# A change to a kernel

A Trainium2 kernel in raw Bass. Each change is traced through the code before it is run; then its result is given, and at the end why.

## The inputs

From the reference program:

~~~python
kernel_name = 'mk_decoder_preln_d1_seqx_r4_af1ab0'
~~~

The reference program's inputs, by name, type and shape:

~~~text
x: float32 [2, 512, 1024]
ctx_4096: float32 [2, 1024, 1024]
L0_attn_w_qkv: float32 [1536, 1024]
L0_attn_b_qkv: float32 [1536]
L0_attn_w_o: float32 [1024, 1024]
L0_attn_b_o: float32 [1024]
L0_xattn_x1_scale: float32 [1]
L0_xattn_x1_zp: float32 [1]
L0_xattn_x2_scale: float32 [1]
L0_xattn_x2_zp: float32 [1]
L0_ffn_W_org: float32 [1024, 1024]
L0_ffn_lora_down: float32 [8, 1024, 64]
L0_ffn_lora_up: float32 [8, 64, 1024]
L0_ffn_lora_keys: float32 [8, 128]
L0_ffn_Wq: float32 [128, 1024]
~~~

## The kernel

This version passes the check below. Parts that the changes do not touch are left out, as marked.

~~~python
from contextlib import ExitStack
from concourse import mybir
F32 = mybir.dt.float32
F32R = mybir.dt.float32r
BF16 = mybir.dt.bfloat16
I32 = mybir.dt.int32
ALU = mybir.AluOpType
ACT = mybir.ActivationFunctionType
AX_X = mybir.AxisListType.X
P = 128
B, S, D = 2, 512, 1024
HD = 32
NH, NKV = 32, 8
GROUP = NH // NKV
NT = S // P
KD = D // P
VW = NKV * HD
NW = 512
# ... lines 19 to 24 left out
SCALE = HD ** -0.5
ROUTE_SCALE = 128 ** -0.5
MASKED = -1e20
HIGHEST = 3e38
RSQRT_SEED = float(0x5F3759DF)
# ... lines 30 to 36 stand in the diff
ROPE_SLOTS = 4
LATE_ROPES = 4
PROBT_SLOTS = 6
MAX_SLOTS = 8
GROUPS = B * NKV
UNITS = GROUPS * NT * GROUP
ROPES = B * (NKV + 2)
# ... lines 44 to 50 stand in the diff
        self.kts, self.width, self.per = kts, width, per
        self.first_piece = 0
    def piece(self, k):
        return self.first_piece + k // self.per
class Plan:
# ... lines 56 to 98 left out
        self.ropes = [("k", 0, 0), ("k", 0, 1)] + [("q", 0, g) for g in range(NKV)]
        self.ropes += [("k", 1, 0), ("k", 1, 1)] + [("q", 1, g) for g in range(NKV)]
        self.rope_no = {key: m for m, key in enumerate(self.ropes)}
        self.place()
        self.cut()
    def add(self, kind, b, nb, tiles, kts, width, per):
# ... lines 105 to 139 left out
    def place(self):
        self.w_slot, self.w_before, self.stage_slot, self.stage_before = [], [], [], []
        held, at, ring, raw_held = {}, 0, W_SLOTS, {}
        for p, piece in enumerate(self.pieces):
# ... lines 144 to 155 left out
            raw = p % stages if p < self.tail_piece else (p - self.tail_piece + STAGE_SLOTS) % stages
# ... lines 157 to 166 left out
        self.done = {}
# ... lines 168 to 379 left out
        if g.b and g.kind in ("k", "v", "q"):
            return self.past(j, ("tokens", 1, 1, NT - 1, 1), 1)
        return True
    def after(self, j, us):
        t = self.at[j] + us
        while j < len(self.at) - 1 and self.at[j] < t:
            j += 1
        return j
def count(engines, upto, engine):
    return sum(e == engine for e in engines[:upto + 1])
class Once:
    def __init__(self, engine):
        self.engine, self.seen = engine, {}
    def wait_ge(self, semaphore, value):
        if self.seen.get(semaphore.name, 0) < value:
# ... lines 395 to 401 stand in the diff
            return stack.enter_context(nc.sbuf_tensor(name, shape, dt))
        def bank(name):
            return stack.enter_context(nc.psum_tensor(name, [P, 512], F32))
        def sem(name):
            return stack.enter_context(nc.semaphore(name))
        act_t = [sb(f"act_t{i}", [P, 2, KD, S], F32R) for i in range(3)]
        NORM_T, ATTN_T, FFN_T, LORA_T = (0, 2), (1, 0), (1, 0), (2, 1)
        def quantised_t(b, k):
            return act_t[1][:, 0, k, :] if b == 0 else act_t[2][:, k // 4, 4 + k % 4, :]
        xres = sb("xres", [P, NT, D])
        xnorm = sb("xnorm", [P, 2, D])
        w_hi = sb("w_hi", [P, W_SLOTS, NW], F32R)
# ... lines 414 to 422 stand in the diff
        prob_t = prob_all[:, P_SLOTS:P_SLOTS + PROBT_SLOTS, :]
        x_second = prob_all[:, P_SLOTS + PROBT_SLOTS - NT * D // S:, :].rearrange("p (t a) c -> p t (a c)", t=NT)
        residual = [xres, prob_all[:, 0:NT * D // S, :].rearrange("p (t a) c -> p t (a c)", t=NT)]
        rope_sb = sb("rope_sb", [P, 2, S])
        ctx_sum = [rope_sb[:, nb, :] for nb in range(NN)]
        ctx_add = sb("ctx_add", [P, NW], F32R)
        neg_max = sb("neg_max", [P, MAX_SLOTS])
        row_sum = sb("row_sum", [P, 2, NT * GROUP])
        inv_sum = sb("inv_sum", [P, NT * GROUP])
        inv_wide = sb("inv_wide", [P, NT, GROUP, HD])
        attn = inv_wide[:, :, :, :].rearrange("p i h d -> p (i h d)")
        bias_qk = sb("bias_qk", [P, NKV + 2])
        bias_v = sb("bias_v", [P, VW])
# ... lines 436 to 442 stand in the diff
        quant_sb = sb("quant_sb", [P, 4])
        inv_scale = sb("inv_scale", [P, 4])
# ... lines 445 to 452 left out
        tok_sum = sb("tok_sum", [P, NT, KD])
        mean_t = sb("mean_t", [P, KD])
# ... lines 455 to 469 stand in the diff
        wq_raw = prob_all[:, 0:2, :].rearrange("p a c -> p (a c)")
        def slot_hi(p, a, b):
            low = plan.pieces[p]["kind"] == "cross" and plan.pieces[p]["nb"] == 1
            return w_spaces[plan.w_slot[p]][1 if low else 0][:, a:b]
        def slot_lo(p, a, b):
            return w_spaces[plan.w_slot[p]][1][:, a:b]
        def raw_of(p):
            return stage_spaces[plan.stage_slot[p]]
        def source_of(p):
            piece = plan.pieces[p]
            kind, b, nb, k = piece["kind"], piece["b"], piece["nb"], piece["k"]
            rows, cols = slice(k * P, (k + 1) * P), slice(nb * NW, (nb + 1) * NW)
            if kind == "q":
                return w_qk[nb, k]
            if kind == "k":
                return w_qk[NKV + nb, k]
            if kind == "v":
                return w_v[k]
            if kind == "down":
                return lora_down[rows, :]
            if kind == "cross":
                return ctx_kv[b, rows, cols]
# ... lines 492 to 510 stand in the diff
        t_score = sem("t_score")
        t_turned = sem("t_turned")
# ... lines 513 to 515 left out
        t_weigh = sem("t_weigh")
        t_ctx = sem("t_ctx")
# ... lines 518 to 525 stand in the diff
        a_inv = sem("a_inv")
        a_attn = sem("a_attn")
# ... lines 528 to 532 left out
        a_down = sem("a_down")
        a_route = sem("a_route")
# ... lines 535 to 542 stand in the diff
        v_attn = sem("v_attn")
        v_ln = sem("v_ln")
# ... lines 545 to 553 left out
        v_route = sem("v_route")
        g_ln = sem("g_ln")
# ... lines 556 to 561 stand in the diff
        g_attn = sem("g_attn")
        g_xbias = sem("g_xbias")
        kinds = [p["kind"] for p in plan.pieces]
        piece_on = []
        for p, kind in enumerate(kinds):
            if plan.on_vector(p):
                piece_on.append("vector")
# ... lines 569 to 601 left out
        def unit(u):
            return u // (NT * GROUP), u // GROUP % NT, u % GROUP
# ... lines 604 to 610 stand in the diff
                yield v // (NT * GROUP)
# ... lines 612 to 639 stand in the diff
                engine.dma_start(residual[b][:, t, :], x[b, t * P:(t + 1) * P, :]).then_inc(d_x[t], 16)
            def load_second(t):
                engine.dma_start(x_second[:, t, :], x[1, t * P:(t + 1) * P, :]).then_inc(d_xb[t], 16)
            def fetch(p):
# ... lines 644 to 646 left out
                elif plan.stage_slot[p] >= STAGE_SLOTS:
                    e.wait_ge(t_pv, GROUPS * NT)
                engine.dma_start(raw_of(p), source_of(p)).then_inc(d_stage[plan.stage_slot[p]], 16)
            def load_output_bias(b):
                if b:
                    e.wait_ge(t_xt, turned_no(3, 0, NT - 1, 1) + 1)
                engine.dma_start(xnorm[:, 0, :], b_o.to_broadcast([P, D])).then_inc(d_bo, 16)
            def swap(m):
                r = rope_space(m)
                e.wait_ge(g_rope, 2 * m + 2)
                if m > ROPES - LATE_ROPES:
                    e.wait_ge(g_add, m)
# ... lines 659 to 688 stand in the diff
            fetch(1)
            load_x(0, 1)
# ... lines 691 to 693 left out
            engine.dma_start(bias_v[:, :], b_v.to_broadcast([P, VW])).then_inc(d_bv, 16)
# ... lines 695 to 698 left out
            fetch(7)
            engine.dma_start(bias_qk[:, :], b_qk).then_inc(d_bqk, 16)
# ... lines 701 to 714 stand in the diff
                for m in swap_at.get(j, ()):
# ... lines 716 to 728 stand in the diff
                        e.wait_ge(*roped(m))
                    load_x(0, t)
                if (3, 0, NT - 1, 1) in at["tokens"].get(j - 2, ()):
                    load_output_bias(1)
                if j == first_unit + UNITS + 6:
                    e.wait_ge(t_pv, GROUPS * NT)
                    for t in range(NT):
                        load_x(1, t)
                for s in range(first, end):
                    g, n, k = plan.steps[s]
# ... lines 739 to 745 stand in the diff
                    e.wait_ge(d_out[t][nb], 32)
        def store(engine, e, b, t, nb):
# ... lines 748 to 752 left out
        def tensor_program(engine):
# ... lines 754 to 759 left out
            def turn_tokens(which, b, t, half):
                e.wait_ge(d_ident, 16)
                if which == 1:
                    e.wait_ge(a_norm, NT * b + t + 1)
                elif which == 2:
                    e.wait_ge(d_identb, 16)
# ... lines 766 to 782 left out
                src = xnorm[:, t % 2, :] if which > 1 else x_second[:, t, :] if b else xres[:, t, :]
                wide, unit_m = psum[:, :], ident_sb[:, :]
                if which == 2:
                    src, wide, unit_m = src.bitcast(BF16), psum[:, :].bitcast(BF16)[:, 0:4 * P], identb_sb[:, :]
                for c in range(4):
                    k = 4 * half + c
                    last = engine.transpose(wide[:, c * P:(c + 1) * P], src[:, k * P:(k + 1) * P], unit_m)
                last.then_inc(t_xt, 1)
                if not own:
                    misc_free.append((a_xt, turned_no(which, b, t, half) + 1) if which == 2 else
                                     (v_xt, low_no(which, b, t, half) + 1))
# ... lines 794 to 806 stand in the diff
                dst = probt_bank[u % 2]
                e.wait_ge(a_exp, u + 1)
# ... lines 809 to 812 left out
                for c in range(i + 1):
                    last = engine.transpose(dst[:, c * P:(c + 1) * P], prob[:, u % P_SLOTS, c * P:(c + 1) * P],
# ... lines 815 to 839 left out
            def multiply_keys():
                e.wait_ge(d_keys, 32)
# ... lines 842 to 863 left out
            def needs(g, n, k):
# ... lines 865 to 868 left out
                elif g.kind == "out":
                    e.wait_ge(g_attn, NKV * g.b + k + 1)
# ... lines 871 to 878 left out
            def operands(g, n, k, p):
# ... lines 880 to 886 left out
                if g.kind == "down":
                    src = act_t[FFN_T[g.b]]
                    return [(slot_hi(p, n * P, n * P + P), src[:, 0, k, :]), (slot_hi(p, n * P, n * P + P), src[:, 1, k, :]),
                            (slot_lo(p, n * P, n * P + P), src[:, 0, k, :])]
                src = act_t[{"v": NORM_T, "out": ATTN_T, "base": FFN_T, "up": LORA_T}[g.kind][g.b]]
                return [(src[:, 0, k, m], slot_hi(p, a, a + g.width)), (src[:, 0, k, m], slot_lo(p, a, a + g.width)),
                        (src[:, 1, k, m], slot_hi(p, a, a + g.width))]
            def step(s):
# ... lines 895 to 898 left out
                if g.kind == "k" and g.b == 0:
                    dst = score_bank[g.nb][:, n * P:(n + 1) * P]
                else:
                    no = plan.tile_no[g.kind, g.b, g.nb, n]
                    dst = dense_bank[no % 2][:, 0:g.width]
# ... lines 904 to 933 left out
        def scalar_program(engine):
            e = Once(engine)
            def make_high(p):
                raw, slot = raw_of(p), plan.stage_slot[p]
                nth = sum(plan.stage_slot[q] == slot for q in range(p + 1))
                e.wait_ge(d_stage[slot], 16 * nth)
                if kinds[p] == "cross":
                    e.wait_ge(v_const, 3)
                    engine.activation(raw, raw, ACT.Relu, bias=quant_sb[:, 3:4],
                                      scale=inv_scale[:, 2:3]).then_inc(a_hi, 1)
                    return
                wait_w_slot(e, p)
                engine.activation(slot_hi(p, 0, NW), raw, ACT.Copy).then_inc(a_hi, 1)
# ... lines 947 to 951 left out
            def normalise(which, b, t):
                src, dst = residual[b][:, t, :], xnorm[:, t % 2, :]
                e.wait_ge(g_norm, norm_no(which, b, t) + 1)
                if which == 1:
                    dst = src = x_second[:, t, :] if b else xres[:, t, :]
# ... lines 957 to 964 left out
                else:
                    e.wait_ge(g_add, ROPES)
                if which == 2:
                    engine.activation(dst, src, ACT.Relu, bias=ln_s[:, 4, t:t + 1],
                                      scale=ln_s[:, 2, t:t + 1]).then_inc(a_qx, 1)
                else:
                    engine.activation(dst, src, ACT.Identity, bias=ln_s[:, 4, t:t + 1],
                                      scale=ln_s[:, 2, t:t + 1]).then_inc(a_norm if which == 1 else a_third, 1)
            def add_bias(m):
                kind, b, nb = plan.ropes[m]
                src = dense_bank[plan.tile_no[kind, b, nb, 0] % 2] if m >= 2 else score_bank[m]
                c = nb if kind == "q" else NKV + nb
                e.wait_ge(*tile_whole(kind, b, nb, plan.by[kind, b, nb].tiles[-1]))
                e.wait_ge(d_bqk, 16)
                if m >= ROPE_SLOTS:
                    e.wait_ge(*roped(m - ROPE_SLOTS))
                if m >= ROPES - LATE_ROPES:
                    e.wait_ge(g_add, ROPES - LATE_ROPES)
# ... lines 983 to 999 stand in the diff
                e.wait_ge(v_max, u + 1)
                if gi >= 2:
                    e.wait_ge(v_inv, gi - 1)
                engine.activation(prob[:, u % P_SLOTS, 0:length], prob[:, u % P_SLOTS, 0:length], ACT.Exp,
                                  bias=neg_max[:, m:m + 1], scale=-1.0,
                                  accum_out=row_sum[:, gi % 2, col:col + 1]).then_inc(a_exp, 1)
            def take_out_turned(u):
                length = (unit(u)[1] + 1) * P
                e.wait_ge(t_turned, u + 1)
                if u >= PROBT_SLOTS:
                    e.wait_ge(t_pv, (u - PROBT_SLOTS) // GROUP + 1)
                engine.activation(prob_t[:, u % PROBT_SLOTS, 0:length], probt_bank[u % 2][:, 0:length],
                                  ACT.Copy).then_inc(a_probt, 1)
            def spread(gi):
# ... lines 1014 to 1016 left out
                engine.activation(inv_wide[:, :, :, :].rearrange("p i h d -> p (i h) d"),
                                  inv_sum[:, :].unsqueeze(2).to_broadcast([P, NT * GROUP, HD]),
                                  ACT.Copy).then_inc(a_wide, 1)
            def take_out_inverse(gi):
                e.wait_ge(t_inv, gi + 1)
                engine.activation(attn, misc_bank[:, :], ACT.Copy).then_inc(a_inv, 1)
            def attn_high(gi):
                b, g = divmod(gi, NKV)
                e.wait_ge(v_attn, gi + 1)
                engine.activation(act_t[ATTN_T[b]][:, 0, g, :], attn, ACT.Copy).then_inc(a_attn, 1)
            def tokens_high(which, b, t, half):
                e.wait_ge(t_xt, turned_no(which, b, t, half) + 1)
                psum = probt_bank[half] if own_banks(which, b) else misc_bank
                src = psum[:, :] if which != 2 else psum[:, :].bitcast(BF16)[:, 0:4 * P]
                engine.activation(tokens_dst(which, b, t, half)[0], src.rearrange("p (k c) -> p k c", k=4),
                                  ACT.Copy).then_inc(a_xt, 1)
# ... lines 1033 to 1039 left out
            def down_high(b, m):
# ... lines 1041 to 1043 left out
                engine.activation(act_t[LORA_T[b]][:, 0, m, :], dense_bank[no % 2][:, :], ACT.Copy,
                                  scale=coef_rows[:, m:m + 1]).then_inc(a_down, 1)
# ... lines 1046 to 1057 left out
            for j, (first, end) in enumerate(plan.slots):
                u = j - first_unit
                if j < NT - 1:
                    normalise(1, 0, j + 1)
                    for half in range(2):
                        tokens_high(1, 0, j + 1, half)
                for gi in ends_at(u, 5):
# ... lines 1065 to 1074 stand in the diff
                    exponentials(u)
                for halves in at["turn"].get(j, ()):
# ... lines 1077 to 1087 stand in the diff
                    if piece_on[p] == "scalar":
                        centre(p)
                for gi in ends_at(u, 2):
# ... lines 1091 to 1093 left out
                for b, t in at["third"].get(j, ()):
# ... lines 1095 to 1101 left out
        def wait_w_slot(e, p):
# ... lines 1103 to 1107 left out
            if plan.w_slot[p] >= W_SLOTS and not plan.w_before[p]:
                e.wait_ge(t_score, UNITS)
# ... lines 1110 to 1115 left out
        def vector_program(engine):
            e = Once(engine)
            done = {"ln": 0, "route": 0}
            def low_piece(p):
                e.wait_ge(a_hi, p + 1)
                engine.tensor_tensor(slot_lo(p, 0, NW), raw_of(p), slot_hi(p, 0, NW).bitcast(F32),
                                     ALU.subtract).then_inc(v_piece, 1)
            def round_off(p):
                e.wait_ge(a_hi, p + 1)
                engine.tensor_scalar(raw_of(p), raw_of(p), 255.0, ROUND, ALU.min, ALU.add).then_inc(v_round, 1)
            def centre(p):
                e.wait_ge(*rounded(p))
# ... lines 1128 to 1143 stand in the diff
                e.wait_ge(t_score, u + 1)
                e.wait_ge(d_mask, 16)
                if u >= P_SLOTS:
                    e.wait_ge(t_turned, u - P_SLOTS + 1)
                engine.tensor_tensor_reduce(prob[:, u % P_SLOTS, 0:length], score_bank[u % 2][:, 0:length],
                                            mask_sb[:, S - length:S], -1.0, HIGHEST, ALU.add, ALU.min,
                                            neg_max[:, m:m + 1]).then_inc(v_max, 1)
            def take_out_turned(u):
                length = (unit(u)[1] + 1) * P
                e.wait_ge(t_turned, u + 1)
                if u >= PROBT_SLOTS:
                    e.wait_ge(t_pv, (u - PROBT_SLOTS) // GROUP + 1)
                engine.tensor_copy(prob_t[:, u % PROBT_SLOTS, 0:length],
                                   probt_bank[u % 2][:, 0:length]).then_inc(v_probt, 1)
            def invert(gi):
                e.wait_ge(a_exp, last_unit(gi) + 1)
# ... lines 1160 to 1162 left out
            def scale_values(gi):
                e.wait_ge(a_inv, gi + 1)
                e.wait_ge(t_pv, NT * gi + NT)
                engine.tensor_tensor(attn, pv_bank[:, :], attn, ALU.mult).then_inc(v_attn, 1)
# ... lines 1167 to 1169 left out
            def wait_ln():
                e.wait_ge(v_ln, done["ln"])
            def norm_stats(which, b, t, half):
                src = residual[b][:, t, :]
                if (which, b) == (1, 0):
                    e.wait_ge(d_x[t], 16)
                elif which == 1:
                    src = x_second[:, t, :]
# ... lines 1178 to 1189 left out
            def tokens_low(which, b, t, half):
# ... lines 1191 to 1193 left out
                src = psum[:, :].rearrange("p (k c) -> p k c", k=4)
                hi, lo = tokens_dst(which, b, t, half)
                e.wait_ge(a_xt, turned_no(which, b, t, half) + 1)
                if which == 3:
                    if b:
                        e.wait_ge(v_route, 2)
                    engine.tensor_reduce(tok_sum[:, t, 4 * half:4 * half + 4], src, AX_X, ALU.add).then_inc(v_sums, 1)
                engine.tensor_tensor(lo, src, hi.bitcast(F32), ALU.subtract).then_inc(v_xt, 1)
            def quantise_second(b, t):
                tile = xnorm[:, t % 2, :]
                e.wait_ge(a_qx, NT * b + t + 1)
                engine.tensor_scalar(tile, tile, 255.0, ROUND, ALU.min, ALU.add).then_inc(v_qx, 1)
            def row_correction(b, t):
                e.wait_ge(a_q8, NT * b + t + 1)
                engine.tensor_scalar(row_corr[:, t:t + 1], row_corr[:, t:t + 1], shift_sum[:, 0:1], scale12[:, 2:3],
                                     ALU.add, ALU.mult).then_inc(v_rowc, 1)
            def take_out_context(b, nb):
# ... lines 1211 to 1214 left out
                else:
                    e.wait_ge(g_rope, 2 * ROPES)
                engine.tensor_scalar(ctx_sum[nb], misc_bank[:, :], scale12[:, 1:2], None, ALU.mult).then_inc(v_ctx, 1)
            def correct(b, t, nb):
                dst = residual[b][:, t, nb * NW:(nb + 1) * NW]
# ... lines 1220 to 1224 left out
            def take_out_tile(s):
                g, n, _ = plan.steps[s]
                src = dense_bank[plan.tile_no[g.kind, g.b, g.nb, n] % 2]
# ... lines 1228 to 1232 left out
                elif g.kind == "out":
                    dst = residual[g.b][:, n, cols]
                    e.wait_ge(g_xbias, NT * g.b + n + 1)
                    engine.tensor_tensor(dst, src[:, :], dst, ALU.add).then_inc(v_evac, 1)
                elif g.kind == "cross":
                    dst = residual[g.b][:, n, cols]
                    e.wait_ge(v_const, 7)
                    e.wait_ge(*evacuated("out", g.b, g.nb, n))
                    engine.scalar_tensor_tensor(dst, src[:, :], scale12[:, 0:1], dst, ALU.mult,
                                                ALU.add).then_inc(v_evac, 1)
                elif g.kind == "down":
                    hi, lo = act_t[LORA_T[g.b]][:, 0, n, :], act_t[LORA_T[g.b]][:, 1, n, :]
                    e.wait_ge(a_down, KR * g.b + n + 1)
                    engine.scalar_tensor_tensor(lo, src[:, :], coef_rows[:, n:n + 1], hi.bitcast(F32), ALU.mult,
                                                ALU.subtract).then_inc(v_evac, 1)
                else:
                    dst = residual[g.b][:, n, cols]
# ... lines 1250 to 1253 left out
                    engine.tensor_tensor(dst, src[:, :], dst, ALU.add).then_inc(v_evac, 1)
# ... lines 1255 to 1257 left out
            def wait_routed():
                e.wait_ge(v_route, done["route"])
# ... lines 1260 to 1282 left out
            def constants():
                e.wait_ge(d_quant, 16)
                engine.reciprocal(inv_scale[:, :], quant_sb[:, :]).then_inc(v_const, 1)
                engine.tensor_tensor(scale12[:, 0:1], quant_sb[:, 0:1], quant_sb[:, 2:3], ALU.mult).then_inc(v_const, 1)
                engine.tensor_scalar(shift[:, :], quant_sb[:, :], -1.0, HALF_RANGE, ALU.mult, ALU.add).then_inc(v_const, 1)
                e.wait_ge(v_const, 4)
                engine.tensor_scalar(scale12[:, 1:3], shift[:, 1:4:2], scale12[:, 0:1], None, ALU.mult).then_inc(v_const, 1)
                engine.tensor_scalar(shift_sum[:, :], shift[:, 1:2], float(KCTX * P), None, ALU.mult).then_inc(v_const, 2)
# ... lines 1291 to 1301 left out
            for j in range(len(plan.slots)):
# ... lines 1303 to 1309 left out
                if j == NT + 2:
                    e.wait_ge(t_keys, 1)
                    engine.tensor_copy(keys_d[:, :, :].rearrange("p k e -> p (k e)"), misc_bank[:, 0:KD * E]).then_inc(v_keys, 1)
                    constants()
                for which, b, t, half in at["tokens"].get(j, ()):
# ... lines 1315 to 1333 stand in the diff
                        route_softmax(g.b)
                        route_coefficients(g.b)
                for b, nb in at["context"].get(j, ()):
                    take_out_context(b, nb)
                for p in at["low"].get(j, ()):
                    if piece_on[p] == "vector":
                        low_piece(p)
                for p in at["round"].get(j, ()):
# ... lines 1342 to 1364 left out
        def gpsimd_program(engine):
            e = Once(engine)
            done = {"ln": 0}
            def rotate(m):
                r = rope_space(m)
                e.wait_ge(a_evac, m + 1)
                e.wait_ge(d_rope, 16)
                if m == ROPES - LATE_ROPES:
                    e.wait_ge(t_xt, turned_no(1, 1, NT - 1, 1) + 1)
                elif m > ROPES - LATE_ROPES:
                    e.wait_ge(d_swap[(m - 1) % 2], 32 * ((m - 1) // 2 + 1))
                engine.tensor_tensor(r["sin"], r["raw"], rope_sb[:, 1, :], ALU.mult).then_inc(g_rope, 1)
                engine.tensor_tensor(r["raw"], r["raw"], rope_sb[:, 0, :], ALU.mult).then_inc(g_rope, 1)
            def add_swapped(m):
                r = rope_space(m)
# ... lines 1380 to 1385 stand in the diff
            def wait_ln():
                e.wait_ge(g_ln, done["ln"])
            def norm_chain(which, b, t):
# ... lines 1389 to 1392 left out
                ln(engine.tensor_scalar(ve, var, EPS, None, ALU.add))
# ... lines 1394 to 1407 left out
                if which == 2:
                    ln(engine.tensor_scalar(tmp, mean, y, -1.0, ALU.mult, ALU.mult))
                    wait_ln()
                    engine.tensor_tensor(shift_by, tmp, quant_sb[:, 1:2], ALU.add).then_inc(g_norm, 1)
                else:
                    engine.tensor_scalar(shift_by, mean, y, -1.0, ALU.mult, ALU.mult).then_inc(g_norm, 1)
            def low_piece(p):
                e.wait_ge(a_hi, p + 1)
                engine.tensor_tensor(slot_lo(p, 0, NW), raw_of(p), slot_hi(p, 0, NW).bitcast(F32),
                                     ALU.subtract).then_inc(g_piece, 1)
            def round_off(p):
                e.wait_ge(a_hi, p + 1)
                engine.tensor_scalar(raw_of(p), raw_of(p), 255.0, ROUND, ALU.min, ALU.add).then_inc(g_round, 1)
            def add_context(p):
# ... lines 1422 to 1432 left out
                engine.tensor_tensor(ctx_add[:, :], first, slot_hi(p, 0, NW).bitcast(F32), ALU.add).then_inc(g_ctx, 1)
            def attn_low(gi):
                b, g = divmod(gi, NKV)
                dst = act_t[ATTN_T[b]]
                e.wait_ge(a_attn, gi + 1)
                engine.tensor_tensor(dst[:, 1, g, :], attn, dst[:, 0, g, :].bitcast(F32),
                                     ALU.subtract).then_inc(g_attn, 1)
            def add_output_bias(b, t):
                e.wait_ge(d_bo, 16 * (b + 1))
                e.wait_ge(d_x[t], 16 * (2 + b))
                engine.tensor_tensor(residual[b][:, t, :], residual[b][:, t, :], xnorm[:, 0, :],
                                     ALU.add).then_inc(g_xbias, 1)
# ... lines 1445 to 1451 left out
            for j in range(len(plan.slots)):
# ... lines 1453 to 1459 left out
                for p in at["low"].get(j, ()):
                    if piece_on[p] == "gpsimd":
                        low_piece(p)
                for p in at["add"].get(j, ()):
                    add_context(p)
                for p in at["round"].get(j, ()):
                    if round_on[p] == "gpsimd":
# ... lines 1467 to 1472 stand in the diff
                    add_output_bias(0, bias_at[j])
                    biased += 1
# ... lines 1475 to 1483 left out
def kernel(x, ctx_4096, L0_attn_w_qkv, L0_attn_b_qkv, L0_attn_w_o, L0_attn_b_o, L0_xattn_x1_scale,
# ... lines 1485 to 1491 left out
    rows = np.array([h * HD + 2 * j + part for first in firsts for part in range(2) for j in range(HD // 2)
# ... lines 1493 to 1496 left out
    b_qk = b_all[rows].reshape(NKV + 2, P).T
    b_v = b_all[D + VW:].reshape(1, VW)
    inv_freq = (1.0 / np.float32(10000.0) ** (np.arange(0, HD, 2, dtype=np.float32) / np.float32(HD))).astype(np.float32)
    angle = inv_freq[:, None] * np.arange(S, dtype=np.float32)[None, :]
    cos, sin = np.cos(angle), np.sin(angle)
    cos, sin = np.repeat(cos, GROUP, axis=0), np.repeat(sin, GROUP, axis=0)
    tables = [np.concatenate([cos, cos]), np.concatenate([sin, -sin])]
# ... lines 1504 to 1510 stand in the diff
        "w_org": np.asarray(L0_ffn_W_org).T,
        "lora_down": np.asarray(L0_ffn_lora_down).transpose(1, 0, 2).reshape(D, ER),
        "lora_up": np.asarray(L0_ffn_lora_up).reshape(ER, D),
        "keys": np.asarray(L0_ffn_lora_keys).T, "w_q": np.asarray(L0_ffn_Wq),
# ... lines 1515 to 1521 stand in the diff
    for name, a in arrays.items():
        feeds[f"in_{name}"] = np.ascontiguousarray(a)
        args.append(nc.dram_tensor(f"in_{name}", a.shape, mybir.dt.from_np(a.dtype), kind="ExternalInput").ap())
    args.append(nc.dram_tensor("out_y", (B, S, D), F32, kind="ExternalOutput").ap())
# ... lines 1526 to 1528 left out
~~~

## The check

Each version is built for the chip and then run in the instruction-level simulator with its race detector on. The run must end, and the outputs must be finite and agree with the reference within bounds. A version can fail by a data race, a semaphore race, a deadlock, NaN or inf, wrong values, a read of memory that it has not written, or a refusal by the build. The simulator fills memory that was never written with NaN and refuses most reads of bytes that still belong to an earlier tile. The race detector takes semaphore waits and drains, with what follows from them, as order. Queue order serves between TensorE's matmuls and transposes, except in the row-tile case below; on another engine it does not order a compute instruction's write after an earlier compute instruction's read, whatever the distance. It also counts as data races, when nothing orders them, two engines on one PSUM bank and 32-partition quadrant, reads included; two matmuls from different row tiles of one tiling mode into one bank and quadrant; and two Pool instructions in which different Q7 cores both read or both write the same 16 partitions, the cores being counted from each operand's start partition. A wait on an engine's compute instruction covers its earlier compute instructions. Most reads of SBUF or PSUM bytes last written under another tensor's name are refused, padding included.

## Change 1, to the kernel above

~~~diff
--- before.py
+++ after.py
@@ -30,7 +30,7 @@
 ROUND = 12582912.0
 HALF_RANGE = 128.0
 W_SLOTS = 8
-TAIL_W_SLOTS = 3
+TAIL_W_SLOTS = 5
 STAGE_SLOTS = 4
 TAIL_STAGE_SLOTS = 4
 P_SLOTS = 4
@@ -44,7 +44,6 @@
 ROUTE_OPS = 7
 WEIGH_AT = 4
 TERMS = 3
-SPLIT_LAG = 4
 class Gemm:
     def __init__(self, kind, b, nb, tiles, kts, width, per):
         self.kind, self.b, self.nb, self.tiles = kind, b, nb, tiles
@@ -395,7 +394,7 @@
             self.seen[semaphore.name] = value
             self.engine.wait_ge(semaphore, value)
 def decoder_layer(nc, x, ctx_kv, w_qk, w_v, b_qk, b_v, w_o, b_o, w_org, lora_down, lora_up, keys, w_q,
-                  quant, rope, ident, ident_b, mask_b, terms, out):
+                  quant, rope, ident, ident_b, mask_b, out):
     plan = Plan()
     with ExitStack() as stack:
         def sb(name, shape, dt=F32):
@@ -414,9 +413,7 @@
         w_lo = sb("w_lo", [P, W_SLOTS, NW], F32R)
         stage = sb("stage", [P, STAGE_SLOTS, NW])
         values_sb = sb("values_sb", [P, B, NT, VW])
-        q_stage = sb("q_stage", [TERMS * HD, NT, GROUP * P])
-        k_stage = sb("k_stage", [TERMS * HD, S])
-        q_stack = sb("q_stack", [P, NT, GROUP * P], F32R)
+        q_stack = sb("q_stack", [P, 2, GROUP, S], F32R)
         k_stack = sb("k_stack", [P, 2, S], F32R)
         prob_all = sb("prob_all", [P, P_SLOTS + PROBT_SLOTS, S])
         prob = prob_all[:, 0:P_SLOTS, :]
@@ -436,7 +433,6 @@
         ident_sb = sb("ident_sb", [P, P])
         identb_sb = sb("identb_sb", [P, P], BF16)
         mask_sb = sb("mask_sb", [P, S], BF16)
-        terms_sb = sb("terms_sb", [TERMS * HD, 4])
         ones_r = sb("ones_r", [P, 1], F32R)
         keys_sb = sb("keys_sb", [P, E])
         keys_d = sb("keys_d", [P, KD, E])
@@ -455,15 +451,15 @@
         soft = sb("soft", [P, 4])
         coef = sb("coef", [P, 2, E])
         coef_rows = sb("coef_rows", [P, KR])
-        rope_dram = nc.dram_tensor("rope_dram", [ROPES, P * S], F32, kind="Internal").ap()
+        rope_dram = nc.dram_tensor("rope_dram", [ROPES, TERMS, P, S], F32, kind="Internal").ap()
         score_bank = [bank("score0"), bank("score1")]
         probt_bank = [bank("probt0"), bank("probt1")]
         pv_bank = bank("pv")
         dense_bank = [bank("dense0"), bank("dense1")]
         misc_bank = bank("misc")
         w_spaces = [(w_hi[:, s, :], w_lo[:, s, :]) for s in range(W_SLOTS)]
-        w_spaces += [(q_stack[:, 0, :], q_stack[:, 1, :]), (q_stack[:, 2, :], q_stack[:, 3, :]),
-                     (k_stack[:, 0, :], k_stack[:, 1, :])]
+        w_spaces += [(q_stack[:, a, h, :], q_stack[:, a, h + 1, :]) for a in range(2) for h in (0, 2)]
+        w_spaces += [(k_stack[:, 0, :], k_stack[:, 1, :])]
         spare = values_sb[:, :, :, :].rearrange("p b t c -> p (b t c)")
         stage_spaces = [stage[:, s, :] for s in range(STAGE_SLOTS)]
         stage_spaces += [spare[:, s * NW:(s + 1) * NW] for s in range(TAIL_STAGE_SLOTS)]
@@ -492,19 +488,21 @@
             return {"out": w_o, "base": w_org, "up": lora_up}[kind][rows, cols]
         rope_tmp = xres[:, :, :].rearrange("p t (a c) -> p (t a) c", a=2)
         def rope_space(m):
+            high = act_t[ATTN_T[plan.ropes[m][1]]][:, m % 2, KD - 1 - m // 2 % 2, :]
             if m >= ROPES - LATE_ROPES:
-                return {"raw": rope_tmp[:, ROPE_SLOTS + 2 + m % 2, :], "sin": xnorm[:, 1, 0:S], "swap": xnorm[:, 1, S:2 * S]}
+                return {"raw": rope_tmp[:, ROPE_SLOTS + 2 + m % 2, :], "sin": xnorm[:, 1, 0:S], "swap": xnorm[:, 1, S:2 * S],
+                        "high": high}
             return {"raw": rope_tmp[:, m % ROPE_SLOTS, :], "sin": rope_tmp[:, ROPE_SLOTS + m % 2, :],
-                    "swap": rope_tmp[:, ROPE_SLOTS + 2 + m % 2, :]}
+                    "swap": rope_tmp[:, ROPE_SLOTS + 2 + m % 2, :], "high": high}
         d_x = [sem(f"d_x{t}") for t in range(NT)]
         d_xb = [sem(f"d_xb{t}") for t in range(NT)]
         d_stage = [sem(f"d_stage{s}") for s in range(len(stage_spaces))]
-        d_bqk, d_bv, d_bo, d_ident, d_rope, d_identb, d_mask, d_keys, d_quant, d_terms = (
-            sem(n) for n in ("d_bqk", "d_bv", "d_bo", "d_ident", "d_rope", "d_identb", "d_mask", "d_keys", "d_quant", "d_terms"))
+        d_bqk, d_bv, d_bo, d_ident, d_rope, d_identb, d_mask, d_keys, d_quant = (
+            sem(n) for n in ("d_bqk", "d_bv", "d_bo", "d_ident", "d_rope", "d_identb", "d_mask", "d_keys", "d_quant"))
         d_swap = [sem(f"d_swap{i}") for i in range(2)]
         d_roped = [sem(f"d_roped{i}") for i in range(ROPE_SLOTS)]
-        d_qstage = [sem(f"d_qstage{i}") for i in range(NT)]
-        d_kstage = sem("d_kstage")
+        d_qstack = [sem(f"d_qstack{i}") for i in range(2)]
+        d_kstack = [sem(f"d_kstack{i}") for i in range(2)]
         d_out = [[sem(f"d_out{t}_{nb}") for nb in range(NN)] for t in range(NT)]
         t_step = sem("t_step")
         t_xt = sem("t_xt")
@@ -518,8 +516,7 @@
         a_hi = sem("a_hi")
         a_piece = sem("a_piece")
         a_evac = sem("a_evac")
-        a_qhi = sem("a_qhi")
-        a_khi = sem("a_khi")
+        a_rhi = sem("a_rhi")
         a_exp = sem("a_exp")
         a_probt = sem("a_probt")
         a_wide = sem("a_wide")
@@ -535,8 +532,6 @@
         v_const = sem("v_const")
         v_round = sem("v_round")
         v_piece = sem("v_piece")
-        v_qlo = sem("v_qlo")
-        v_klo = sem("v_klo")
         v_max = sem("v_max")
         v_probt = sem("v_probt")
         v_inv = sem("v_inv")
@@ -556,6 +551,7 @@
         g_norm = sem("g_norm")
         g_rope = sem("g_rope")
         g_add = sem("g_add")
+        g_rlo = sem("g_rlo")
         g_piece = sem("g_piece")
         g_round = sem("g_round")
         g_ctx = sem("g_ctx")
@@ -604,7 +600,7 @@
         def last_unit(gi):
             return NT * GROUP * (gi + 1) - 1
         def roped(m):
-            return d_roped[m % ROPE_SLOTS], 16 * (m // ROPE_SLOTS + 1)
+            return d_roped[m % ROPE_SLOTS], 16 * TERMS * (m // ROPE_SLOTS + 1)
         def ends_at(u, lag):
             v = u - lag
             if 0 <= v < UNITS and v % (NT * GROUP) == NT * GROUP - 1:
@@ -612,28 +608,30 @@
         first_unit = plan.first_unit_slot
         at = plan.tables
         turn_evac_at, rope_mult_at, rope_add_at, rope_out_at = {}, {}, {}, {}
+        rope_high_at, rope_low_at, loadable = {}, {}, {}
         for m, (kind, b, nb) in enumerate(plan.ropes):
             g = plan.by[kind, b, nb]
             j = plan.slot_of[plan.last_step[kind, b, nb, g.tiles[-1]]] + 1
             turn_evac_at.setdefault(j, []).append(m)
             rope_mult_at.setdefault(plan.after(j, 0.5), []).append(m)
             rope_add_at.setdefault(plan.after(j, 5.5), []).append(m)
-            rope_out_at.setdefault(plan.after(j, 7.0), []).append(m)
+            rope_high_at.setdefault(plan.after(j, 6.5), []).append(m)
+            rope_low_at.setdefault(plan.after(j, 7.5), []).append(m)
+            rope_out_at.setdefault(plan.after(j, 9.0), []).append(m)
+            loadable[m] = plan.after(j, 13.0)
         x_again_at = {}
         for t in range(NT):
             last_job = ROPES - 1 if t == NT - 1 else ROPES - LATE_ROPES - 1
             x_again_at.setdefault(next(j for j, ms in rope_out_at.items() if last_job in ms) + 2, []).append(t)
         bias_at = {max(j for j, ts in x_again_at.items() if t in ts) + 4 + 2 * t: t for t in range(NT)}
         swap_at = {j + 1: ms for j, ms in rope_mult_at.items()}
-        load_at = {}
+        load_at, latest = {}, 0
         for gi in range(GROUPS):
-            for i in range(NT):
-                early = first_unit + NT * GROUP * (gi - 2) + GROUP * (i + 1) + 1 + SPLIT_LAG + 2
-                load_at.setdefault(max(early, 0) if gi > 1 else 0, []).append((gi, i))
-        split_at = {}
-        for gi in range(1, GROUPS):
-            for i in range(NT):
-                split_at[first_unit + NT * GROUP * (gi - 1) + GROUP * (i + 1) + 1 + SPLIT_LAG] = (gi, i)
+            b, g = divmod(gi, NKV)
+            jobs = plan.rope_no["q", b, g], plan.rope_no["k", b, g // GROUP]
+            free = first_unit + NT * GROUP * (gi - 1) + 2 if gi > 1 else 0
+            latest = max(latest, free, *(loadable[m] for m in jobs))
+            load_at.setdefault(latest, []).append(gi)
         def sync_program(engine):
             e = Once(engine)
             def load_x(b, t):
@@ -659,30 +657,14 @@
                 engine.dma_start(r["swap"][0:P // 2, :], r["sin"][P // 2:P, :]).then_inc(d_swap[m % 2], 16)
                 engine.dma_start(r["swap"][P // 2:P, :], r["sin"][0:P // 2, :]).then_inc(d_swap[m % 2], 16)
             def put_roped(m):
-                e.wait_ge(g_add, m + 1)
-                raw = rope_space(m)["raw"]
-                if plan.ropes[m][0] == "k":
-                    dst, src = rope_dram[m].rearrange("(p c) -> p c", p=P), raw
-                else:
-                    dst, src = rope_dram[m].rearrange("(i p c) -> p i c", i=NT, p=P), raw.rearrange("p (i c) -> p i c", i=NT)
-                engine.dma_start(dst, src).then_inc(d_roped[m % ROPE_SLOTS], 16)
-            def load_keys(gi):
-                b, g = divmod(gi, NKV)
-                m = plan.rope_no["k", b, g // GROUP]
-                if gi:
-                    e.wait_ge(v_klo, gi)
-                    e.wait_ge(a_khi, gi)
-                e.wait_ge(*roped(m))
-                rows = rope_dram[m].rearrange("(r h c) -> h r c", r=HD, h=GROUP)[g % GROUP]
-                engine.dma_start(k_stage[:, :], rows.unsqueeze(1).to_broadcast([HD, TERMS, S])).then_inc(d_kstage, 16)
-            def load_queries(gi, i):
-                m = plan.rope_no["q", gi // NKV, gi % NKV]
-                if gi:
-                    e.wait_ge(v_qlo, NT * (gi - 1) + i + 1)
-                    e.wait_ge(a_qhi, NT * (gi - 1) + i + 1)
-                e.wait_ge(*roped(m))
-                rows = rope_dram[m].rearrange("(i r w) -> i r w", i=NT, r=HD)[i]
-                engine.dma_start(q_stage[:, i, :], rows.unsqueeze(1).to_broadcast([HD, TERMS, GROUP * P])).then_inc(d_qstage[i], 16)
+                r, done = rope_space(m), d_roped[m % ROPE_SLOTS]
+                low = 1 if plan.ropes[m][0] == "k" else 2
+                e.wait_ge(a_rhi, m + 1)
+                for term in range(TERMS):
+                    if term != low:
+                        engine.dma_start(rope_dram[m, term], r["high"].bitcast(F32)).then_inc(done, 16)
+                e.wait_ge(g_rlo, m + 1)
+                engine.dma_start(rope_dram[m, low], r["raw"]).then_inc(done, 16)
             load_x(0, 0)
             fetch(0)
             engine.dma_start(ident_sb[:, :], ident).then_inc(d_ident, 16)
@@ -701,14 +683,12 @@
             engine.dma_start(rope_sb[:, :, :], rope).then_inc(d_rope, 16)
             engine.dma_start(wq_raw, w_q).then_inc(d_keys, 16)
             engine.dma_start(keys_sb[:, :], keys).then_inc(d_keys, 16)
-            engine.dma_start(terms_sb[:, :], terms).then_inc(d_terms, 16)
             engine.dma_start(mask_sb[:, :], mask_b).then_inc(d_mask, 16)
             engine.dma_start(identb_sb[:, :], ident_b).then_inc(d_identb, 16)
             engine.dma_start(quant_sb[:, :], quant.to_broadcast([P, 4])).then_inc(d_quant, 16)
             for t in range(NT):
                 load_second(t)
             load_output_bias(0)
-            roped_out, loads = 0, []
             for j, (first, end) in enumerate(plan.slots):
                 for p in at["fetch"].get(j, ()):
                     fetch(p)
@@ -716,13 +696,6 @@
                     swap(m)
                 for m in rope_out_at.get(j, ()):
                     put_roped(m)
-                    roped_out = m + 1
-                loads += load_at.get(j, [])
-                while loads and plan.rope_no["q", loads[0][0] // NKV, loads[0][0] % NKV] < roped_out:
-                    gi, i = loads.pop(0)
-                    if i == 0:
-                        load_keys(gi)
-                    load_queries(gi, i)
                 for t in x_again_at.get(j, ()):
                     late = range(ROPES - LATE_ROPES) if t < NT - 1 else range(ROPES)
                     for m in late[-ROPE_SLOTS:]:
@@ -739,7 +712,6 @@
                     if s and k == 0 and plan.steps[s - 1][0].kind == "up":
                         before, tile, _ = plan.steps[s - 1]
                         store(engine, e, before.b, tile, before.nb)
-            assert not loads
             store(engine, e, 1, NT - 1, 1)
             for t in range(NT):
                 for nb in range(NN):
@@ -794,13 +766,13 @@
             def score(u):
                 gi, i, h = unit(u)
                 length = (i + 1) * P
-                e.wait_ge(v_klo, gi + 1)
-                e.wait_ge(v_qlo, NT * gi + i + 1)
+                e.wait_ge(d_kstack[gi % 2], 16 * (gi // 2 + 1))
+                e.wait_ge(d_qstack[gi % 2], 16 * (gi // 2 + 1))
                 if u >= 2:
                     e.wait_ge(v_max, u - 1)
                 else:
                     e.wait_ge(a_evac, u + 1)
-                engine.matmul(score_bank[u % 2][:, 0:length], q_stack[0:TERMS * HD, i, h * P:(h + 1) * P],
+                engine.matmul(score_bank[u % 2][:, 0:length], q_stack[0:TERMS * HD, gi % 2, h, i * P:(i + 1) * P],
                               k_stack[0:TERMS * HD, gi % 2, 0:length], start=True, stop=True).then_inc(t_score, 1)
             def turn_probabilities(u):
                 i = unit(u)[1]
@@ -983,17 +955,10 @@
                     e.wait_ge(*roped(m - 2))
                 engine.activation(rope_space(m)["raw"], src[:, :], ACT.Identity,
                                   bias=bias_qk[:, c:c + 1]).then_inc(a_evac, 1)
-            def queries_high(gi, i):
-                e.wait_ge(d_qstage[i], 16 * (gi + 1))
-                if gi:
-                    e.wait_ge(t_score, NT * GROUP * (gi - 1) + GROUP * (i + 1))
-                engine.activation(q_stack[0:TERMS * HD, i, :], q_stage[:, i, :], ACT.Identity, scale=terms_sb[:, 0:1]).then_inc(a_qhi, 1)
-            def keys_high(gi):
-                e.wait_ge(d_kstage, 16 * (gi + 1))
-                e.wait_ge(d_terms, 16)
-                if gi >= 2:
-                    e.wait_ge(t_score, last_unit(gi - 2) + 1)
-                engine.activation(k_stack[0:TERMS * HD, gi % 2, :], k_stage[:, :], ACT.Identity, scale=terms_sb[:, 2:3]).then_inc(a_khi, 1)
+            def rope_high(m):
+                r = rope_space(m)
+                e.wait_ge(g_add, m + 1)
+                engine.activation(r["high"], r["raw"], ACT.Copy).then_inc(a_rhi, 1)
             def exponentials(u):
                 gi, i, h = unit(u)
                 length, col, m = (i + 1) * P, i * GROUP + h, u % MAX_SLOTS
@@ -1065,10 +1030,8 @@
                     take_out_inverse(gi)
                 for m in turn_evac_at.get(j, ()):
                     add_bias(m)
-                if j == first_unit:
-                    keys_high(0)
-                    for i in range(NT):
-                        queries_high(0, i)
+                for m in rope_high_at.get(j, ()):
+                    rope_high(m)
                 if 0 <= u - 3 < UNITS and probt_on[u - 3] == "scalar":
                     take_out_turned(u - 3)
                 if 0 <= u < UNITS:
@@ -1077,11 +1040,6 @@
                     tokens_high(*halves)
                 for norm in at["apply"].get(j, ()):
                     normalise(*norm)
-                if j in split_at:
-                    gi, i = split_at[j]
-                    if i == 0:
-                        keys_high(gi)
-                    queries_high(gi, i)
                 for p in at["hi"].get(j, ()):
                     make_high(p)
                 for p in at["centre"].get(j, ()):
@@ -1128,16 +1086,6 @@
                 wait_w_slot(e, p)
                 engine.tensor_scalar(slot_hi(p, 0, NW), raw_of(p), -(ROUND + HALF_RANGE), None,
                                      ALU.add).then_inc(v_piece, 1)
-            def queries_low(gi, i):
-                dst = q_stack[0:TERMS * HD, i, :]
-                e.wait_ge(a_qhi, NT * gi + i + 1)
-                engine.scalar_tensor_tensor(dst, q_stage[:, i, :], terms_sb[:, 1:2], dst.bitcast(F32), ALU.mult,
-                                            ALU.add).then_inc(v_qlo, 1)
-            def keys_low(gi):
-                dst = k_stack[0:TERMS * HD, gi % 2, :]
-                e.wait_ge(a_khi, gi + 1)
-                engine.scalar_tensor_tensor(dst, k_stage[:, :], terms_sb[:, 3:4], dst.bitcast(F32), ALU.mult,
-                                            ALU.add).then_inc(v_klo, 1)
             def maximum(u):
                 gi, i, h = unit(u)
                 length, m = (i + 1) * P, u % MAX_SLOTS
@@ -1315,19 +1263,10 @@
                     tokens_low(which, b, t, half)
                     if (which, t, half) == (3, NT - 1, 1):
                         route_mean(b)
-                if j == first_unit:
-                    keys_low(0)
-                    for i in range(NT):
-                        queries_low(0, i)
                 if 0 <= u < UNITS:
                     maximum(u)
                 if 0 <= u - 3 < UNITS and probt_on[u - 3] == "vector":
                     take_out_turned(u - 3)
-                if j - 1 in split_at:
-                    gi, i = split_at[j - 1]
-                    if i == 0:
-                        keys_low(gi)
-                    queries_low(gi, i)
                 for s in range(*plan.slots[j]):
                     g, n, k = plan.steps[s]
                     if (g.kind, n, k) == ("down", 0, WEIGH_AT):
@@ -1380,6 +1319,22 @@
                 e.wait_ge(d_swap[m % 2], 32 * (m // 2 + 1))
                 e.wait_ge(g_rope, 2 * m + 2)
                 engine.tensor_tensor(r["raw"], r["raw"], r["swap"], ALU.add).then_inc(g_add, 1)
+            def rope_low(m):
+                r = rope_space(m)
+                e.wait_ge(a_rhi, m + 1)
+                engine.tensor_tensor(r["raw"].bitcast(F32R), r["raw"], r["high"].bitcast(F32), ALU.subtract).then_inc(g_rlo, 1)
+            def load_stacks(gi):
+                b, g = divmod(gi, NKV)
+                mk, mq = plan.rope_no["k", b, g // GROUP], plan.rope_no["q", b, g]
+                if gi >= 2:
+                    e.wait_ge(t_score, last_unit(gi - 2) + 1)
+                e.wait_ge(*roped(mk))
+                rows = rope_dram[mk].rearrange("a (r h) c -> h r a c", h=GROUP)[g % GROUP]
+                engine.dma_start(k_stack[0:TERMS * HD, gi % 2, :], rows.bitcast(F32R)).then_inc(d_kstack[gi % 2], 16)
+                e.wait_ge(*roped(mq))
+                rows = rope_dram[mq].rearrange("a (r h) c -> r a (h c)", h=GROUP)
+                engine.dma_start(q_stack[0:TERMS * HD, gi % 2, :, :].rearrange("p h c -> p (h c)"),
+                                 rows.bitcast(F32R)).then_inc(d_qstack[gi % 2], 16)
             def ln(instruction):
                 instruction.then_inc(g_ln, 1)
                 done["ln"] += 1
@@ -1467,6 +1422,10 @@
                         round_off(p)
                 for m in rope_add_at.get(j, ()):
                     add_swapped(m)
+                for m in rope_low_at.get(j, ()):
+                    rope_low(m)
+                for gi in load_at.get(j, ()):
+                    load_stacks(gi)
                 for gi in ends_at(u, 7):
                     attn_low(gi)
                 if j in bias_at:
@@ -1504,7 +1463,6 @@
     rope = (np.stack(tables, axis=1) * np.float64(SCALE) ** 0.5).astype(np.float32)
     mask = np.concatenate([np.zeros((P, S - P)), np.where(np.tril(np.ones((P, P), bool)), 0.0, MASKED)],
                           axis=1).astype(ml_dtypes.bfloat16)
-    terms = np.array([[1, 0, 1, 0], [1, 0, -1, 1], [-1, 1, 1, 0]], np.float32)
     arrays = {
         "x": np.asarray(x), "ctx_kv": np.asarray(ctx_4096), "w_qk": w_qk, "w_v": w_v, "b_qk": b_qk, "b_v": b_v,
         "w_o": np.asarray(L0_attn_w_o).T, "b_o": np.asarray(L0_attn_b_o).reshape(1, D),
@@ -1515,7 +1473,7 @@
         "quant": np.concatenate([np.asarray(a).reshape(1, 1) for a in
                                  (L0_xattn_x1_scale, L0_xattn_x1_zp, L0_xattn_x2_scale, L0_xattn_x2_zp)], axis=1),
         "rope": rope, "ident": np.eye(P, dtype=np.float32),
-        "ident_b": np.eye(P, dtype=ml_dtypes.bfloat16), "mask_b": mask, "terms": np.tile(terms, (HD, 1)),
+        "ident_b": np.eye(P, dtype=ml_dtypes.bfloat16), "mask_b": mask,
     }
     nc = bacc.Bacc("TRN2", target_bir_lowering=False, num_devices=1, dynamic_dma_scratch_size=1024)
     feeds, args = {}, []
~~~

### Trace

1. Hunks in order.
- TAIL_W_SLOTS 3→5; SPLIT_LAG and input `terms` go.
- q_stage, k_stage and terms_sb go; q_stack becomes [P,2,GROUP,S].
- rope_dram becomes [ROPES,TERMS,P,S]; w_spaces takes four pairs from q_stack and one from k_stack.
- rope_space gains "high" in act_t.
- d_qstack/d_kstack replace the stage semaphores; a_rhi and g_rlo replace a_qhi, a_khi, v_qlo and v_klo.
- roped counts 48 per use; tables are added for high, low and load; put_roped sends three DMAs.
- score reads q_stack by gi%2; scalar gains rope_high; vector loses its splits; gpsimd gains rope_low and load_stacks.

2. Space and names. Per partition, q_stage (4·512·4 = 8192 B), k_stage (2048 B) and the 16 B terms go, and q_stack grows from 8192 to 16384 B: the total falls by about 2 KiB. w_spaces has 8 + 4 + 1 = 13 entries, matching 8 + 5. The argument order is "quant, rope, ident, ident_b, mask_b, out", matching the dict and the signature. Whether a left-out line still names SPLIT_LAG cannot be seen.

3. Are the terms right? `low = 1 if ... "k" else 2`. A k job writes DRAM terms [hi, lo, hi] and a q job writes [hi, hi, lo]. The products are hi·hi + hi·lo + lo·hi, as the removed table gave. Sound.

4. Are the load shapes right? For k, "a (r h) c -> h r a c" at g%4 gives [32,3,512], into k_stack[0:96] at partition 3r+a. For q, "a (r h) c -> r a (h c)": h steps one row of 512, so (h c) merges to 2048, and rows land at the same 3r+a. score takes `q_stack[0:TERMS * HD, gi % 2, h, i * P:(i + 1) * P]`: head h, token tile i. The contraction indices agree between the operands, both F32R on 96 partitions from 0.

5. Are the DMAs legal on their queues? The Trainium skill's DMA page says that a float32r destination always counts as a cast, and that casts need GpSimd issue. load_stacks writes F32R and is issued by gpsimd. put_roped is issued by sync, with `r["high"].bitcast(F32)` and the F32 raw into F32 DRAM, so no cast. Each load has 96 contiguous rows of 2 or 8 KiB, roughly six per SDMA engine; with the 1024-byte scratch setting the builder's accounting is not shown. A small residual risk.

6. Operands of rope_low: gpsimd tensor_tensor, SBUF only, output `raw.bitcast(F32R)`, like the existing slot_lo writes. It waits a_rhi m+1, which follows rope_high's wait on g_add m+1, so add_swapped's write on other Q7 cores is complete and ACT's read of raw is over. The in-place write is safe, and the DMA of raw waits g_rlo m+1.

7. Who else touches the high buffers? Batch 0 has act_t[1] rows 6 and 7, slot m%2. m=0:[0,7], 1:[1,7], 2:[0,6], 3:[1,6], 4:[0,7], up to 9:[1,7]. The reuse distance is 4: rope_high(4) overwrites what put_roped(0) read. ACT's add_bias(4) earlier ran `e.wait_ge(*roped(m - ROPE_SLOTS))`, now 48, so all three DMAs are done. Closed.

8. Batch 1 (m=10..19) uses act_t[0], which is also NORM_T[0]. rope_high(10) waits g_add 11, back through a_evac to add_bias(10)'s tile_whole wait on the batch 1 k matmuls. TensorE completes matmuls in order, so the earlier batch 0 k, v and q reads are covered, provided the plan runs v of batch 0 earlier; that order is in left-out lines, though values are needed by the first units.

9. Attention writes into the same rows. attn_high(6) writes act_t[1][:,0,6], last held by m=6, loaded for gi=4. attn_high(7) writes [0,7], held by m=8, loaded for gi=6. The tight case is attn_low(14), writing act_t[0][:,1,6], which is m=19's high (19%2=1, 19//2%2=1). m=19 serves gi=15. attn_low(14) sits at slot first_unit + 239 + 7 = 246; load_stacks(15), with `e.wait_ge(*roped(mq))`, sits at first_unit + 226 unless the rope table delays it, and tensor scores gi=15 from 240. So Pool itself has waited for roped(19) first. Closed unless the plan runs that job extremely late.

10. Semaphores. d_roped[m%4] reaches 48 per use; m+4's DMAs are issued only after add_bias(m+4) saw m's 48, so no partial sums mix. d_qstack[gi%2] value 16·(gi//2+1): load gi waits t_score of last_unit(gi−2), whose scores waited for the former load. No second increment is in flight.

11. Stack overwrite. load_stacks(2) waits `t_score >= last_unit(0) + 1` = 16, so the k and q reads of group 0 are over. The last, gi=15, waits 224. Tail weight slots wait `t_score, UNITS`, after every load was consumed. Closed by `e.wait_ge(t_score, UNITS)`.

12. Deadlock? ACT now both produces (rope_high) and waits for roped. add_bias(m) waits roped(m−4), and in a late case roped(m−2); that needs rope_high(m−2) earlier on ACT, that is, 6.5 µs after job m−2. The late q jobs are spread between attention units, and a job needs 8 k-steps of three 512-column matmuls, about 5 µs alone, so two jobs span about 10 µs. Program order holds on that estimate. Four jobs span far more.

13. Pool against sync: rope_low at 7.5, put_roped at 9.0, load at 13.0, so each wait looks to an earlier slot. In one sync slot swaps precede put_roped. In one Pool slot add, low and load follow in that order. score(0) needs load 0; its slot against first_unit depends on plan lines left out. The former chain of out, load and split also took time, and for later groups the split had finished some slots ahead of the group's first score, so about 6 µs more for loading fits roughly. Not provable from the printed lines.

14. x reload: x_again still waits roped(12..15), or 16..19 for the last tile, now at 48 each, so raw is free. bias_at follows later slots by the same formula.

15. Weighing: no fault was found in shapes, terms, casts or buffer reuse. The riskiest new access is rope_high's use of live act_t rows, closed by add_bias's roped wait and by load_stacks' roped(mq) wait ahead of attn_low. The residual risks are a schedule cycle in unseen plan lines and the SWDGE scratch. The forecast is a pass.

Verdict before the run: it passes the check (chance of passing: 77 in 100).

### Result

The version passed the check.

## Why change 1 passed

A near version deadlocked:

~~~text
DeadlockException: Deadlock detected!
simulate(): machine quiescent with 10 timeline(s) still parked — deadlock:
  Core 0: SP waits for an instruction of its own.
  Core 0: SP is stuck at I-112 (DMACopy, kernel.py:656): d_roped0 (Sem127) is 0 and must be >= 48. SP I-117 (DMACopy, kernel.py:664) would add 16, but comes 3 instructions after this wait, on the same engine; 14 more instructions would add to it.
  Core 0: ACT is stuck at I-743 (Activation, kernel.py:960): g_add (Sem189) is 2 and must be >= 3. PL I-4295 (TensorTensor, kernel.py:1320) would add 1, but comes 1 instruction after I-4294, where PL is stuck; 17 more instructions would add to it.
[cut]
~~~

From that version to this one (the hunks that bear on the fault; 2 others are left out):

~~~diff
--- before.py
+++ after.py
@@ -490,8 +489,10 @@
         rope_tmp = xres[:, :, :].rearrange("p t (a c) -> p (t a) c", a=2)
         def rope_space(m):
+            high = act_t[ATTN_T[plan.ropes[m][1]]][:, m % 2, KD - 1 - m // 2 % 2, :]
             if m >= ROPES - LATE_ROPES:
-                return {"raw": rope_tmp[:, ROPE_SLOTS + 2 + m % 2, :], "sin": xnorm[:, 1, 0:S], "swap": xnorm[:, 1, S:2 * S]}
+                return {"raw": rope_tmp[:, ROPE_SLOTS + 2 + m % 2, :], "sin": xnorm[:, 1, 0:S], "swap": xnorm[:, 1, S:2 * S],
+                        "high": high}
             return {"raw": rope_tmp[:, m % ROPE_SLOTS, :], "sin": rope_tmp[:, ROPE_SLOTS + m % 2, :],
-                    "swap": rope_tmp[:, ROPE_SLOTS + 2 + m % 2, :]}
+                    "swap": rope_tmp[:, ROPE_SLOTS + 2 + m % 2, :], "high": high}
         d_x = [sem(f"d_x{t}") for t in range(NT)]
         d_xb = [sem(f"d_xb{t}") for t in range(NT)]
@@ -652,6 +653,6 @@
                 r = rope_space(m)
                 e.wait_ge(g_rope, 2 * m + 2)
-                if m >= 2:
-                    e.wait_ge(*roped(m - 1 if m > ROPES - LATE_ROPES else m - 2))
+                if m > ROPES - LATE_ROPES:
+                    e.wait_ge(g_add, m)
                 engine.dma_start(r["swap"][0:P // 2, :], r["sin"][P // 2:P, :]).then_inc(d_swap[m % 2], 16)
                 engine.dma_start(r["swap"][P // 2:P, :], r["sin"][0:P // 2, :]).then_inc(d_swap[m % 2], 16)
@@ -662,5 +663,5 @@
                 for term in range(TERMS):
                     if term != low:
-                        engine.dma_start(rope_dram[m, term], r["swap"]).then_inc(done, 16)
+                        engine.dma_start(rope_dram[m, term], r["high"].bitcast(F32)).then_inc(done, 16)
                 e.wait_ge(g_rlo, m + 1)
                 engine.dma_start(rope_dram[m, low], r["raw"]).then_inc(done, 16)
@@ -958,5 +959,5 @@
                 r = rope_space(m)
                 e.wait_ge(g_add, m + 1)
-                engine.activation(r["swap"].bitcast(F32R), r["raw"], ACT.Copy).then_inc(a_rhi, 1)
+                engine.activation(r["high"], r["raw"], ACT.Copy).then_inc(a_rhi, 1)
             def exponentials(u):
                 gi, i, h = unit(u)
~~~

The riskiest place is the rounded copy that sync must send out while later rotations go on. The code's rule is that sync executes its waits in program order, so it must never wait on a DMA it issues later.

In the near version rope_high wrote into `r["swap"]`, and put_roped sent that buffer out. A later swap on it therefore had to wait `e.wait_ge(*roped(m - 1 if m > ROPES - LATE_ROPES else m - 2))`. The message shows SP waiting for d_roped0 >= 48 with the value at 0, while the DMA that would add to it, I-117, stands 3 instructions later on SP. That value is roped(0), and by the hunk's line numbers line 656 is swap's first DMA, so the stuck call is swap(2), issued ahead of put_roped(0). ACT stuck at g_add >= 3 fits rope_high(2), which needs add_swapped(2) and so that swap.

The passing version places the copy in `high = act_t[...][:, m % 2, KD - 1 - m // 2 % 2, :]`. The swap buffer no longer has to outlive the output DMAs, so swap waits only g_rope and, for m > 16, `e.wait_ge(g_add, m)`; that addition needs swap(m-1), issued earlier on sync. The high rows repeat every four jobs within a batch, where `e.wait_ge(*roped(m - ROPE_SLOTS))` in add_bias precedes rope_high.

On a chip. No chip run of this version is shown, and a pass in the simulator leaves that open.

The trace in hindsight. The forecast was right. Step 7 decided it: the distance of 4 and add_bias's wait at 48 recount correctly. Step 13 is wrong that the former split had finished ahead of the group's first score: `split_at` put tile i = 0 seven slots ahead of the group's first unit, but i = 3 at first_unit + 16·gi + 5, after it. In step 14, 48 is the gain per use; those waits are for 192 and 240. The deadlock search in steps 12 and 13 never tested swap's own waits, where the near version hung; step 13 notes only that swaps precede put_roped in a slot. Its "each wait looks to an earlier slot" was not shown, since `plan.after` can return one slot for two offsets. Step 12 rested on a time estimate, and steps 8 and 13 on left-out plan lines. Under the simulator the pass settles the doubts about SWDGE scratch in step 5, the order in step 8 and score(0) against its load in step 13.

To carry over. When a buffer gains an outgoing DMA on an in-order queue, check whether its next reuse makes that same queue wait for a DMA it issues only later; here separate act_t rows, reused four jobs apart, avoided that wait.
